# A change to a kernel

A Trainium2 kernel in raw Bass. Each change is traced through the code before it is run; then its result is given, and at the end why.

## The inputs

The reference program's inputs, by name, type and shape:

~~~text
L0_attn_x: float32 [2, 1024, 256]
L0_attn_W_in: float32 [1344, 256]
L0_attn_conv_w: float32 [768, 4]
L0_attn_dt_bias: float32 [64]
L0_attn_A_log: float32 [64]
L0_attn_D: float32 [64]
L0_attn_norm_w: float32 [512]
L0_attn_W_out: float32 [256, 512]
L0_ffn_w_gate: float32 [256, 8]
L0_ffn_w_gate_up: float32 [8, 256, 256]
L0_ffn_w_down: float32 [8, 128, 256]
L0_ffn_w_sh_gate_up: float32 [256, 1024]
L0_ffn_w_sh_down: float32 [512, 256]
L1_attn_w_qkv: float32 [768, 256]
L1_attn_b_qkv: float32 [768]
L1_attn_w_out: float32 [256, 256]
L1_attn_b_out: float32 [256]
L1_ffn_w1: float32 [1024, 256]
L1_ffn_b1: float32 [1024]
L1_ffn_w2: float32 [256, 1024]
L1_ffn_b2: float32 [256]
L2_attn_ln_scale: float32 [256]
L2_attn_ln_bias: float32 [256]
L2_attn_mix_k: float32 [256]
L2_attn_mix_v: float32 [256]
L2_attn_mix_r: float32 [256]
L2_attn_time_first: float32 [256]
L2_attn_time_decay: float32 [256]
L2_attn_Wk: float32 [256, 256]
L2_attn_Wv: float32 [256, 256]
L2_attn_Wr: float32 [256, 256]
L2_attn_Wo: float32 [256, 256]
L2_ffn_wq_gate: int32 [704, 256]
L2_ffn_s_gate: float32 [704]
L2_ffn_wq_up: int32 [704, 256]
L2_ffn_s_up: float32 [704]
L2_ffn_wq_down: int32 [256, 704]
L2_ffn_s_down: float32 [256]
L3_attn_ln1_g: float32 [256]
L3_attn_ln1_b: float32 [256]
L3_attn_ln2_g: float32 [256]
L3_attn_ln2_b: float32 [256]
L3_attn_tm_g: float32 [256]
L3_attn_tm_b: float32 [256]
L3_attn_time_decay: float32 [256]
L3_attn_time_first: float32 [256]
L3_attn_Wk: float32 [256, 256]
L3_attn_Wv: float32 [256, 256]
L3_attn_Wr: float32 [256, 256]
L3_attn_Wo: float32 [256, 256]
L3_attn_bo: float32 [256]
L3_attn_cm_g: float32 [256]
L3_attn_cm_b: float32 [256]
L3_attn_Wck: float32 [256, 1024]
L3_attn_Wcv: float32 [1024, 256]
L3_attn_Wcr: float32 [256, 256]
L3_ffn_router_weight: float32 [8, 256]
L3_ffn_router_bias: float32 [8]
L3_ffn_gate_up_proj: float32 [8, 256, 512]
L3_ffn_gate_up_proj_bias: float32 [8, 512]
L3_ffn_down_proj: float32 [8, 256, 256]
L3_ffn_down_proj_bias: float32 [8, 256]
~~~

## The kernel

This version passes the check below. Parts that the changes do not touch are left out, as marked.

~~~python
from contextlib import ExitStack
import concourse.bass as bass
from concourse import mybir
from concourse.alu_op_type import AluOpType as ALU
F32 = mybir.dt.float32
BF16 = mybir.dt.bfloat16
I32 = mybir.dt.int32
U32 = mybir.dt.uint32
ACT = mybir.ActivationFunctionType
AX = mybir.AxisListType
P = 128
BATCH, SEQ, DIM = 2, 1024, 256
TOKENS = BATCH * SEQ
TILES = TOKENS // P
GROUP = 512
GT = GROUP // P
HALVES = SEQ // GROUP
DK = DIM // P
HID, HEADS, HEAD_P, STATE, CONV_K = 512, 64, 8, 128, 4
CONV_BLK = (HID + 2 * STATE) // P
Z_BLK = HID // P
D_IN = 2 * HID + 2 * STATE + HEADS
N_EXP = 8
SHARED = 4
# ... lines 25 to 43 left out
Q_BLK = -(-QH // P)
# ... lines 45 to 48 left out
    def __init__(self, sem, per, credit=0, base=0):
        self.sem, self.per, self.credit, self.base = sem, per, credit, base
    def grant(self, eng):
        eng.sem_inc(self.sem, self.credit)
    def done(self, trip, n=None):
        n = self.per - 1 if n is None else n
        return self.base + self.credit + trip * self.per + n + 1
# ... lines 56 to 61 left out
    def wait_room(self, pe, trip, n):
        pe.wait_ge(self.freed.sem, self.freed.room(trip, n))
    def wait_filled(self, eng, trip, n):
        eng.wait_ge(self.filled.sem, self.filled.done(trip, n))
# ... lines 66 to 70 left out
def layer0(nc, mem, ctx, io):
    sb, ps, sem = mem.scoped(ctx, "l0")
    BLK = 32
# ... lines 74 to 79 stand in the diff
    w, moe = mem.l0, mem.moe
    before = sb("before", [P, 1, P])
    after = sb("after", [P, P])
# ... lines 83 to 87 left out
    xa = sb("xa", [P, TILES, DIM])
# ... lines 89 to 110 left out
    until = sb("until", [P, NB - 1, P])
# ... lines 112 to 125 left out
    owner = sb("owner", [P, MOE_TILES], I32)
# ... lines 127 to 131 left out
    fill = flat[:, 0:P].rearrange("p (e t) -> p e t", e=N_EXP)
# ... lines 133 to 137 left out
    tables = [wide[:, (8 + i) * P:(9 + i) * P] for i in range(8)]
    lg, rank, chosen, first = [t.rearrange("p (t e) -> p t e", e=N_EXP) for t in tables[0:4]]
# ... lines 140 to 147 stand in the diff
    hmT = [xa[:, 4, i * P:(i + 1) * P] for i in range(2)]
    oe = [xa[:, 14 + i, :] for i in range(2)]
# ... lines 150 to 167 stand in the diff
                names += [("down", g, 2 * u - 2), ("down", g, 2 * u - 1)]
        for c in range(NCH):
            for k in range(PIECES):
                for f in steps_at.get((g, c, k), []):
                    names += tile_jobs(f)
                if c == 0 and k % 2 == 1:
                    names.append(("down", g, 2 * SHARED - 2 + k // 2))
                if (c, k) == (NCH - 1, 1) and g + 1 < GROUPS:
                    names += [("xT", g + 1, i) for i in range(DK)]
    order = [(n, 4 + i % 3) for i, n in enumerate(names)]
# ... lines 178 to 184 stand in the diff
            order += [(("near", g, c), 0), (("state", g, c), 1), (("far", g, c), 1), (("y", g, c), 2), (("tok", g, c), 3)]
            if (g % HALVES, c) != (HALVES - 1, NCH - 1):
                order.append((("next", g, c), 3))
    jobs = Jobs(mem, banks, 1, order)
# ... lines 189 to 195 left out
    pre_ready = Event(sem("l0_pre_ready"), CONV_BLK)
    z_ready = Event(sem("l0_z_ready"), Z_BLK)
    conv_ready = Event(sem("l0_conv_ready"), CONV_BLK)
    xbc_ready = Event(sem("l0_xbc_ready"), CONV_BLK)
    silu_ready = Event(sem("l0_silu_ready"), SHARED)
    hid_ready = Event(sem("l0_hid_ready"), SHARED, credit=2)
# ... lines 202 to 208 left out
    bc_landed = [sem(f"l0_bc_landed{k}") for k in range(PIECES)]
    dd_ready = Event(sem("l0_dd_ready"), NCH * PIECES)
# ... lines 211 to 215 left out
    e_ready = Event(sem("l0_e_ready"), NCH * PIECES)
    m_ready = Event(sem("l0_m_ready"), NCH * PIECES)
    strip_done = Event(sem("l0_strip_done"), NCH * PIECES, credit=PIECES)
# ... lines 219 to 233 left out
    xgT_ready = Event(moe.xgT_ready, MOE_TILES)
    s_ready = Event(moe.s_ready, MOE_TILES)
    h_ready = Event(moe.h_ready, MOE_TILES)
    hT_ready = Event(moe.hT_ready, MOE_TILES)
    oe_ready = Event(moe.oe_ready, MOE_TILES)
    added = Event(moe.added, TILES)
    slots_in, slots_out = mem.slots_in, mem.slots_out
    block = ctx.enter_context(nc.Block())
    @block.sync
    def _(sp):
# ... lines 244 to 249 left out
        sp.dma_start(mem.cols[:, :], io["cols"]).then_inc(mem.col_ready, 16)
        sp.dma_start(w.sh_gate_up, io["w_sh_gate_up"].rearrange("(k p) n -> p k n", p=P)).then_inc(w.ffn_sem, 16)
        sp.dma_start(w.down[:, 0:SHARED, :], io["w_sh_down"].rearrange("(e p) n -> p e n", p=P)).then_inc(w.ffn_sem, 16)
# ... lines 253 to 260 left out
        sp.dma_start(w.gate_up,
                     io["w_gate_up"].rearrange("(ek p) f -> p ek f", p=P)).then_inc(w.moe_sem, 16)
        sp.dma_start(w.down[:, SHARED:, :], io["w_down"].rearrange("(e p) n -> p e n", p=P)).then_inc(w.moe_sem, 16)
# ... lines 264 to 274 left out
        def tile_step(f):
# ... lines 276 to 279 left out
            if 0 <= i < MOE_TILES:
                sp.wait_ge(oe_ready.sem, oe_ready.done(0, i))
                sp.dma_start(slots_out[i * P:(i + 1) * P, :], oe[i % 2]).then_inc(moe.oe_out[i % 2], 16)
        for g in range(GROUPS):
# ... lines 284 to 287 left out
            sp.wait_ge(lc_out, 16 * PIECES * (g + 1))
# ... lines 289 to 293 left out
            for c in range(NCH):
                if (g, c) == places[0][0:2]:
                    sp.wait_ge(moe.scattered, 16 * TOP_K * TILES)
# ... lines 297 to 303 left out
        jobs.wait_filled(sp, 0, ("gu", MOE_TILES - 1))
        sp.dma_start(l1.w2, io["w2T"].rearrange("(k p) n -> p k n", p=P)).then_inc(l1.sem, 16)
        jobs.wait_filled(sp, 0, ("in", GROUPS - 1, CONV_BLK + Z_BLK - 1))
        sp.dma_start(l1.w1, io["w1T"].rearrange("(k p) n -> p k n", p=P)).then_inc(l1.sem, 16)
    @block.tensor
    def _(pe):
        def mm(out, lhsT, rhs, start=True, stop=True, **kw):
            return nc.tensor.matmul(out, lhsT, rhs, start=start, stop=stop, **kw)
# ... lines 312 to 327 left out
        def in_proj(g, j):
            c0 = HID + j * P if j < CONV_BLK else (j - CONV_BLK) * P
            jobs.wait_room(pe, 0, ("in", g, j))
            for k in range(DK):
                last = mm(jobs.bank(("in", g, j)), w.win[:, k, c0:c0 + P], xnT[:, k, :], k == 0, k == DK - 1)
            jobs.fill(last, ("in", g, j))
        def sums(g):
            a_all = a[:, g * GT:(g + 1) * GT, :].rearrange("p c h -> p (c h)")
            jobs.wait_room(pe, 0, ("sums", g))
            mm(jobs.bank(("sums", g))[:, 0:256], within[:, :, :].rearrange("p q i -> p (q i)"), a_all)
            jobs.fill(mm(jobs.bank(("sums", g))[:, 256:512], before[:, 0, :], a_all), ("sums", g))
            jobs.wait_room(pe, 0, ("since", g))
            mm(jobs.bank(("since", g))[:, 0:256], until[:, 0, :], a_all)
            jobs.fill(mm(jobs.bank(("since", g))[:, 256:512], until[:, 1, :], a_all), ("since", g))
            jobs.wait_room(pe, 0, ("until", g))
            mm(jobs.bank(("until", g))[:, 0:256], until[:, 2, :], a_all)
            jobs.fill(mm(jobs.bank(("until", g))[:, 256:512], after[:, :], a_all), ("until", g))
            jobs.wait_room(pe, 0, ("all", g))
            jobs.fill(mm(jobs.bank(("all", g))[:, 0:256], ones[:, 0:P], a_all), ("all", g))
        def unit(g, u):
            for i, half in ((0, "gate"), (1, "up")):
                jobs.wait_room(pe, 0, (half, g, u))
                for k in range(DK):
                    last = mm(jobs.bank((half, g, u)), w.gu(u, k, i), xnT[:, k, :], k == 0, k == DK - 1)
                jobs.fill(last, (half, g, u))
        def down(g, n):
            u, t0 = n // 2, 2 * (n % 2)
            jobs.wait_room(pe, 0, ("down", g, n))
            pe.wait_ge(hid_ready.sem, hid_ready.done(g, u))
            for i in range(2):
                last = mm(jobs.bank(("down", g, n))[:, DIM * i:DIM * (i + 1)],
# ... lines 359 to 388 stand in the diff
                for k in range(DK):
# ... lines 390 to 395 stand in the diff
                last = nc.tensor.transpose(jobs.bank(("tok", g, c))[:, k * P:(k + 1) * P],
                                           xbc[:, k, c * P:(c + 1) * P], ident[:, :])
            jobs.fill(last, ("tok", g, c))
        def b_and_cb(g, c):
# ... lines 400 to 402 left out
            nc.tensor.transpose(bank[:, 0:P], xbc[:, 4, tok], ident[:, :])
            mm(bank[:, P:2 * P], xbc[:, 4, tok], xbc[:, 5, tok])
            for q in range(NB):
                part = slice(c * P + q * BLK, c * P + (q + 1) * BLK)
# ... lines 407 to 423 left out
        def near(g, c, k):
            n = c * PIECES + k
            if k == 0:
                pe.wait_ge(xp_ready.sem, xp_ready.done(g, c))
                jobs.wait_room(pe, 0, ("near", g, c))
            pe.wait_ge(m_ready.sem, m_ready.done(g, n))
            bank = jobs.bank(("near", g, c))
            for i in range(PH):
                h = k * PH + i
                last = mm(bank[32 * (h % 4):32 * (h % 4) + 32, (h // 4) * BLK:(h // 4 + 1) * BLK],
                          xp[:, h, :], e[:, k, i, :], skip_group_check=True)
            last.then_inc(strip_done.sem, 1)
# ... lines 436 to 449 left out
        def out_proj(g, c):
            if (g, c) == (0, 0):
                pe.wait_ge(wn_ready.sem, 1)
            pe.wait_ge(yg_ready.sem, yg_ready.done(g, c))
            pe.wait_ge(ysq_ready.sem, ysq_ready.done(g, c))
            jobs.wait_room(pe, 0, ("out", g, c))
            bank = jobs.bank(("out", g, c))
            for k in range(Z_BLK):
                mm(bank[:, 256:257], ysq[:, k, :], ones[:, 0:1], k == 0, k == Z_BLK - 1)
            for k in range(Z_BLK):
                last = mm(bank[:, 0:DIM], yg[:, k, :], w.out[:, k, :], k == 0, k == Z_BLK - 1)
            jobs.fill(last, ("out", g, c))
# ... lines 462 to 468 left out
        for g in range(1, GROUPS):
            for j in blocks[g - 1]:
                in_proj(0, j)
            pe.wait_ge(xa_ready.sem, xa_ready.done(0, g))
            turn_rows("early", g, xa[:, g * GT:(g + 1) * GT, :])
            side(g, xnT2)
        in_proj(0, CONV_BLK + Z_BLK - 1)
# ... lines 476 to 478 left out
        mm(jobs.bank("counts")[:, 0:P], prior, every)
# ... lines 480 to 490 stand in the diff
                if u == SHARED - 1:
# ... lines 492 to 495 left out
                if u > 0:
                    down(g, 2 * u - 2)
                    down(g, 2 * u - 1)
            for c in range(NCH):
                from_before(g, c)
                for k in range(PIECES):
# ... lines 502 to 506 left out
                    if c == 0 and k % 2 == 1:
                        down(g, 2 * SHARED - 2 + k // 2)
                    if k == 2 and c + 1 < NCH:
                        b_and_cb(g, c + 1)
                    if k == 3 and c > 0:
                        out_proj(g, c - 1)
                    if (c, k) == (NCH - 1, 1) and g + 1 < GROUPS:
# ... lines 514 to 520 stand in the diff
            jobs.wait_filled(act, 0, (name, g, 1))
            nc.scalar.activation(dst[:, 1, :], jobs.bank((name, g, 1)), ACT.Copy).then_inc(xnT_act.sem, 1)
            jobs.free(act.drain(), (name, g, 1))
        def in_proj(g, j):
            jobs.wait_filled(act, 0, ("in", g, j))
            if j < CONV_BLK:
                if j == 0 and g > 0:
                    act.wait_ge(conv_ready.sem, conv_ready.done(g - 1))
                nc.scalar.activation(pre[:, j, CONV_K - 1:], jobs.bank(("in", g, j)), ACT.Copy).then_inc(
                    pre_ready.sem, 1)
            else:
                if j == CONV_BLK and g > 0:
                    act.wait_ge(yg_ready.sem, yg_ready.done(g - 1))
                nc.scalar.activation(zs[:, j - CONV_BLK, :], jobs.bank(("in", g, j)), ACT.Silu).then_inc(
                    z_ready.sem, 1)
            jobs.free(act.drain(), ("in", g, j))
        def block_sums(g):
            jobs.wait_filled(act, 0, ("all", g))
            jobs.wait_filled(act, 0, ("sums", g))
            bank = jobs.bank(("sums", g))
            nc.scalar.activation(lc[:, :, :].rearrange("p c h -> p (c h)"), bank[:, 0:256], ACT.Copy).then_inc(
# ... lines 542 to 544 left out
            jobs.free(act.drain(), ("sums", g))
            for i, part in enumerate(("since", "until")):
                jobs.wait_filled(act, 0, (part, g))
                last = nc.scalar.activation(decay[:, 2 * i:2 * i + 2, :, :].rearrange("p s c h -> p (s c h)"),
                                            jobs.bank((part, g)), ACT.Exp)
                jobs.free(act.drain(), (part, g))
# ... lines 551 to 553 left out
            jobs.free(act.drain(), ("all", g))
# ... lines 555 to 571 left out
        def exps(g, c, k):
            n = c * PIECES + k
            part = bc[:, k, :, :]
            act.wait_ge(dd_ready.sem, dd_ready.done(g, n))
            nc.scalar.activation(part, part, ACT.Relu, scale=-1.0)
            act.drain()
            act.wait_ge(strip_done.sem, strip_done.room(g, n))
# ... lines 579 to 584 stand in the diff
                if i >= 2:
                    act.wait_ge(h_ready.sem, h_ready.done(0, i - 2))
                nc.scalar.activation(tanh[:, i % 2, :], jobs.bank(("gu", i))[:, 0:P], ACT.Tanh, scale=0.5).then_inc(
                    s_ready.sem, 1)
            if 0 <= f - 3 < MOE_TILES:
                i = f - 3
                jobs.wait_filled(act, 0, ("dn", i))
                if i >= 2:
# ... lines 593 to 605 stand in the diff
        act.wait_ge(mem.l0_row_ready, 16)
        nc.scalar.activation(exp_a[:, :], row("A_log"), ACT.Exp).then_inc(expa_ready.sem, 1)
        turned("xT", 0, xnT)
        blocks = ((0, 1, 2), (3, 4, 5), (6, 7, 8))
        for g in range(1, GROUPS):
            for j in blocks[g - 1]:
                in_proj(0, j)
# ... lines 613 to 615 left out
        in_proj(0, CONV_BLK + Z_BLK - 1)
# ... lines 617 to 620 left out
        act.drain()
        nc.scalar.activation(a[:, :, :], a[:, :, :], ACT.Ln, bias=1.0).then_inc(soft_ready.sem, 1)
# ... lines 623 to 631 stand in the diff
                if u < SHARED - 1:
                    conv_silu(g, 2 * u)
                    conv_silu(g, 2 * u + 1)
            act.wait_ge(hid_ready.sem, hid_ready.done(g, SHARED - 1))
# ... lines 636 to 638 left out
            for k in range(PIECES):
                exps(g, 0, k)
            for c in range(NCH):
# ... lines 642 to 648 left out
                act.wait_ge(strip_done.sem, strip_done.done(g, (c + 1) * PIECES - 1))
# ... lines 650 to 652 left out
                nc.scalar.activation(yd[:, :, :].rearrange("p a i -> p (a i)"), jobs.bank(("near", g, c)),
                                     ACT.Copy).then_inc(yd_ready.sem, 1)
                jobs.free(act.drain(), ("near", g, c))
                for f in steps_at.get((g, c, PIECES - 1), []):
                    tile_step(f)
# ... lines 658 to 664 stand in the diff
        nc.gpsimd.memset(mem.lower[:, :, :], 1.0)
        nc.gpsimd.memset(mem.ones[:, :], 1.0)
        nc.gpsimd.memset(mem.ident[:, :], 0.0)
        pool.drain()
        nc.gpsimd.affine_select(out=mem.ident[:, :], in_=mem.ident[:, :], compare_op=ALU.not_equal, fill=1.0,
# ... lines 670 to 710 left out
        pool.wait_ge(mem.col_ready, 16)
# ... lines 712 to 744 left out
        def scatter(t):
            if t == 0:
                pool.wait_ge(moe.slots_ready, 1)
                pool.wait_ge(cleared, 16 * CLEARS)
            for i in range(TOP_K):
                nc.gpsimd.indirect_dma_start(slots_in, bass.IndirectOffsetOnAxis(slot_u[:, i, t:t + 1], 0),
                                             xa[:, t, :], None).then_inc(moe.scattered, 16)
        def fetch(t):
            if t == 0:
# ... lines 754 to 789 stand in the diff
    def _(dve):
        def down_add(g, n):
            t0 = g * GT + 2 * (n % 2)
            dve.drain()
            jobs.wait_filled(dve, 0, ("down", g, n))
            xt = x[:, t0:t0 + 2, :].rearrange("p t d -> p (t d)")
            jobs.free(nc.vector.tensor_tensor(xt, jobs.bank(("down", g, n)), xt, ALU.add), ("down", g, n))
        def out_stats(g, c):
            jobs.wait_filled(dve, 0, ("out", g, c))
            nc.vector.tensor_scalar(yr[:, 0:1], jobs.bank(("out", g, c))[:, 256:257], 1.0 / HID, 1e-5, ALU.mult,
                                    ALU.add).then_inc(ssq_ready.sem, 1)
        def out_add(g, c):
            dve.drain()
            dve.wait_ge(yr_ready.sem, yr_ready.done(g, c))
            xt = x[:, g * GT + c, :]
            jobs.free(nc.vector.scalar_tensor_tensor(out=xt, in0=jobs.bank(("out", g, c))[:, 0:DIM], scalar=yr[:, 1:2],
                                                     in1=xt, op0=ALU.mult, op1=ALU.add), ("out", g, c))
# ... lines 807 to 916 left out
        def conv(g, j):
            dve.wait_ge(pre_ready.sem, pre_ready.done(g, j))
            nc.vector.tensor_scalar(xbc[:, j, :], pre[:, j, 0:GROUP], col("conv_w", j * CONV_K), None, ALU.mult)
            for i in range(1, CONV_K):
                dve.drain()
                nc.vector.scalar_tensor_tensor(out=xbc[:, j, :], in0=pre[:, j, i:i + GROUP],
                                               scalar=col("conv_w", j * CONV_K + i), in1=xbc[:, j, :],
                                               op0=ALU.mult, op1=ALU.add)
            if g % HALVES == HALVES - 1:
                nc.vector.memset(pre[:, j, 0:CONV_K - 1], 0.0)
            else:
                nc.vector.tensor_copy(pre[:, j, 0:CONV_K - 1], pre[:, j, GROUP:])
            dve.drain().then_inc(conv_ready.sem, 1)
# ... lines 930 to 956 left out
        def near(g, c, k):
            n = c * PIECES + k
            dve.wait_ge(e_ready.sem, e_ready.done(g, n))
            nc.vector.tensor_tensor(e[:, k, :, :], e[:, k, :, :], spread(cbd[:, :], 1, PH),
                                    ALU.mult).then_inc(m_ready.sem, 1)
        def from_state(g, c):
            jobs.wait_filled(dve, 0, ("state", g, c))
# ... lines 964 to 969 stand in the diff
            if c == 0:
# ... lines 971 to 995 left out
        def tile_step(f):
            if 0 <= f - 1 < MOE_TILES:
                i = f - 1
                dve.wait_ge(s_ready.sem, s_ready.done(0, i))
                if i >= 2:
                    jobs.wait_filled(dve, 0, ("th", i - 2))
# ... lines 1002 to 1005 left out
                nc.vector.scalar_tensor_tensor(out=hm[i % 2], in0=hm[i % 2], scalar=0.5, in1=bank[:, P:2 * P],
                                               op0=ALU.mult, op1=ALU.mult).then_inc(h_ready.sem, 1)
                jobs.free(dve.drain(), ("gu", i))
            if 0 <= f - 2 < MOE_TILES:
                i = f - 2
                jobs.wait_filled(dve, 0, ("th", i))
                if i >= 2:
                    jobs.wait_filled(dve, 0, ("dn", i - 2))
# ... lines 1014 to 1023 stand in the diff
        jobs.grant(dve)
# ... lines 1025 to 1033 left out
        normalise(0, xa).then_inc(xa_ready.sem, 1)
# ... lines 1035 to 1037 left out
        turned("xT", 0, xnT)
        dve.wait_ge(mem.l0_row_ready, 16)
# ... lines 1040 to 1051 stand in the diff
        route()
        for q in range(NB):
            rows = slice(q * BLK, (q + 1) * BLK)
            nc.vector.tensor_copy(diag[rows, :], before[rows, 0, rows])
            nc.vector.tensor_copy(turn[:, q, :].rearrange("p (s e) -> p s e", s=4),
# ... lines 1057 to 1068 stand in the diff
                    down_add(g, 2 * u - 2)
                    down_add(g, 2 * u - 1)
                if u == SHARED - 2:
# ... lines 1072 to 1095 stand in the diff
                    take_xs(g, c + 1)
                elif g + 1 < GROUPS:
                    turned("xT", g + 1, xnT)
# ... lines 1099 to 1104 stand in the diff
                    if g == 0:
                        dve.wait_ge(moe.scattered, 16 * TOP_K * TILES)
                    else:
                        jobs.wait_filled(dve, 0, ("xT", g, DK - 1))
# ... lines 1109 to 1127 stand in the diff
        self.banks, self.place = banks, {}
        uses = {}
        for job, b in order:
            self.place[job] = (b, uses.get(b, 0))
            uses[b] = uses.get(b, 0) + 1
# ... lines 1133 to 1141 left out
    def bank(self, job):
        return self.banks[:, self.place[job][0], :]
    def wait_room(self, pe, trip, job):
        b, n = self.place[job]
        pe.wait_ge(self.freed[b].sem, self.freed[b].room(trip, n))
    def fill(self, last, job):
        last.then_inc(self.filled[self.place[job][0]].sem, 1)
    def wait_filled(self, eng, trip, job):
        b, n = self.place[job]
        eng.wait_ge(self.filled[b].sem, self.filled[b].done(trip, n))
    def free(self, last, job):
        last.then_inc(self.freed[self.place[job][0]].sem, 1)
HB_TILES = SEQ // P
FFN_BLK = 8
BIT_EPS = 1e-8
def layer1(nc, mem, ctx, io):
    sb, ps, sem = mem.scoped(ctx, "l1")
    x, ident, ones, col, row, w = mem.x, mem.ident, mem.ones, mem.col, mem.row, mem.l1
# ... lines 1160 to 1181 left out
    order = []
# ... lines 1183 to 1200 left out
    jobs = Jobs(mem, banks, BATCH, order)
# ... lines 1202 to 1209 left out
    h_ready = Event(sem("l1_h_ready"), FFN_BLK * HALVES)
# ... lines 1211 to 1225 left out
        def mm(out, lhsT, rhs, start=True, stop=True):
            return nc.tensor.matmul(out, lhsT, rhs, start=start, stop=stop)
# ... lines 1228 to 1322 left out
        for i, part in enumerate((w.w1, w.w2)):
# ... lines 1324 to 1385 left out
        for part in (w2.gate, w2.up):
# ... lines 1387 to 1503 left out
def layer2(nc, mem, ctx, io):
    sb, ps, sem = mem.scoped(ctx, "l2")
    x, ident, ones, col, row, w = mem.x, mem.ident, mem.ones, mem.col, mem.row, mem.l2
# ... lines 1507 to 1516 left out
    part = sb("part", [P, DK, GROUP])
# ... lines 1518 to 1546 left out
    jobs = Jobs(mem, banks, 1, [(n, i % 8) for i, n in enumerate(names)])
# ... lines 1548 to 1561 left out
    h_ready = Event(sem("l2_h_ready"), Q_BLK, credit=2)
# ... lines 1563 to 1569 left out
    def _(pe):
        def mm(out, lhsT, rhs, start=True, stop=True):
            return nc.tensor.matmul(out, lhsT, rhs, start=start, stop=stop)
# ... lines 1573 to 1595 left out
        def down(g):
# ... lines 1597 to 1699 left out
    def _(dve):
# ... lines 1701 to 1753 left out
        def add(name, g):
            if name == "down":
                dve.wait_ge(skip_added.sem, skip_added.done(g))
            for t in range(GT // 2):
                jobs.wait_filled(dve, 0, (name, g, t))
                xt = x[:, g * GT + 2 * t:g * GT + 2 * t + 2, :]
                last = nc.vector.tensor_tensor(xt, xt, jobs.bank((name, g, t)).rearrange(
                    "p (t d) -> p t d", t=2), ALU.add)
                jobs.free(last, (name, g, t))
            dve.drain()
# ... lines 1764 to 1803 left out
        def sums(g):
            dve.wait_ge(kvr_ready.sem, kvr_ready.done(g))
            dve.wait_ge(exp_ready.sem, exp_ready.done(g, 1))
            nc.vector.tensor_tensor(c2v[:, :, :], c2[:, :, :], vv[:, :, :], ALU.mult)
            for k in range(DK):
                nc.vector.tensor_tensor_scan(den[:, k, 1:], c1[:, k, :], c2[:, k, :], initial=den[:, k, 0:1],
                                             op0=ALU.mult, op1=ALU.add)
            dve.drain()
            for k in range(DK):
                nc.vector.tensor_tensor_scan(num[:, k, 1:], c1[:, k, :], c2v[:, k, :], initial=num[:, k, 0:1],
                                             op0=ALU.mult, op1=ALU.add)
            dve.drain()
# ... lines 1816 to 1886 left out
        last = groups - 1
# ... lines 1888 to 1896 left out
GROUPS = TOKENS // GROUP
TOP_K = 2
MOE_TILES = (TOP_K * TOKENS - N_EXP) // P + N_EXP
# ... lines 1900 to 1914 left out
def layer3(nc, mem, ctx, io, out):
    sb, ps, sem = mem.scoped(ctx, "l3")
    x, ident, ones, col, row, w = mem.x, mem.ident, mem.ones, mem.col, mem.row, mem.l3
# ... lines 1918 to 1953 left out
    owner = sb("owner", [P, MOE_TILES], I32)
# ... lines 1955 to 1957 left out
    xgT = [dead[:, 3, :].rearrange("p (k t) -> p k t", k=DK), w.spare[:, 0, :].rearrange("p (k t) -> p k t", k=DK)]
# ... lines 1959 to 1970 left out
    got = [flat[:, i, :] for i in range(4)] + [dead[:, i, :] for i in range(4)]
    PAIRS = len(got) // TOP_K
# ... lines 1973 to 2016 left out
    jobs = Jobs(mem, banks, 1, [(n, i % 8) for i, n in enumerate(names)])
# ... lines 2018 to 2033 left out
    owner_ready = sem("l3_owner_ready")
# ... lines 2035 to 2041 stand in the diff
    h_ready = Event(moe.h_ready, MOE_TILES, base=MOE_TILES)
    hT_ready = Event(moe.hT_ready, MOE_TILES, base=MOE_TILES)
    oe_ready = Event(moe.oe_ready, MOE_TILES, base=MOE_TILES)
    added = Event(moe.added, TILES, base=TILES)
# ... lines 2046 to 2054 left out
    def _(sp):
# ... lines 2056 to 2065 left out
        sp.wait_ge(moe.scattered, scattered_base + 16 * TOP_K * TILES)
        for i in range(3):
            load(i)
        for i in range(MOE_TILES + 2):
            if i + 3 < MOE_TILES:
                jobs.wait_filled(sp, 0, ("tx", i))
                load(i + 3)
            if i >= 2:
                n = i - 2
                sp.wait_ge(oe_ready.sem, oe_ready.done(0, n))
                sp.dma_start(mem.slots_out[n * P:(n + 1) * P, :], oe[n % 2]).then_inc(moe.oe_out[n % 2], 16)
        out_d = out.rearrange("(g t p) d -> g p t d", p=P, t=GT)
        for g in range(GROUPS):
            sp.wait_ge(added.sem, added.done(0, (g + 1) * GT - 1))
# ... lines 2080 to 2082 left out
    def _(pe):
        def mm(out, lhsT, rhs, start=True, stop=True):
            return nc.tensor.matmul(out, lhsT, rhs, start=start, stop=stop)
# ... lines 2086 to 2111 left out
        def tx(i):
            pe.wait_ge(moe.xg_landed[i % 3], xg_base + 16 * (i // 3 + 1))
            jobs.wait_room(pe, 0, ("tx", i))
            for k in range(DK):
                last = nc.tensor.transpose(jobs.bank(("tx", i))[:, k * P:(k + 1) * P], xg[i % 3][:, k * P:(k + 1) * P],
                                           ident[:, :])
            jobs.fill(last, ("tx", i))
        expert = {}
        def gu(i):
# ... lines 2121 to 2132 left out
        def th(i):
# ... lines 2134 to 2136 left out
                last = nc.tensor.transpose(jobs.bank(("th", i))[:, k * P:(k + 1) * P], u_[:, i % 2, k * P:(k + 1) * P],
                                           ident[:, :])
            jobs.fill(last, ("th", i))
        def dn(i):
# ... lines 2141 to 2221 left out
    def _(act):
# ... lines 2223 to 2250 left out
        def tx(i):
# ... lines 2252 to 2260 left out
        def th(i):
# ... lines 2262 to 2267 left out
        def dn(i):
# ... lines 2269 to 2271 left out
            nc.scalar.activation(oe[i % 2], jobs.bank(("dn", i))[:, 0:DIM], ACT.Copy).then_inc(oe_ready.sem, 1)
# ... lines 2273 to 2308 left out
    def _(pool):
# ... lines 2310 to 2332 left out
        def scatter(g):
            if g == 0:
                pool.wait_ge(moe.slots_ready, 2)
            for t in range(2 * g, 2 * g + 2):
                for i in range(TOP_K):
                    nc.gpsimd.indirect_dma_start(mem.slots_in, bass.IndirectOffsetOnAxis(slot_u[:, i, t:t + 1], 0),
                                                 xn[:, t, :], None).then_inc(moe.scattered, 16)
        def fetch(t):
            if t == 0:
                for i in range(2):
                    pool.wait_ge(moe.oe_out[i], oe_base[i] + 16 * ((MOE_TILES - i + 1) // 2))
                pool.wait_ge(h_ready.sem, h_ready.done(0))
            if t >= PAIRS:
                pool.wait_ge(added.sem, added.done(0, t - PAIRS))
            for i in range(TOP_K):
                nc.gpsimd.indirect_dma_start(got[TOP_K * (t % PAIRS) + i], None, mem.slots_out,
                                             bass.IndirectOffsetOnAxis(slot_u[:, i, t:t + 1], 0)).then_inc(
                    moe.fetched[t % PAIRS], 16)
# ... lines 2351 to 2356 left out
    def _(dve):
# ... lines 2358 to 2482 left out
        def gu(i):
# ... lines 2484 to 2589 left out
        def add(t):
            dve.wait_ge(moe.fetched[t % PAIRS], fetched_base + 16 * TOP_K * (t // PAIRS + 1))
            for i in range(TOP_K):
                last = nc.vector.scalar_tensor_tensor(out=x[:, t, :], in0=got[TOP_K * (t % PAIRS) + i],
                                                      scalar=share[:, i, t:t + 1], in1=x[:, t, :],
                                                      op0=ALU.mult, op1=ALU.add)
                if i + 1 < TOP_K:
                    dve.drain()
            last.then_inc(added.sem, 1)
# ... lines 2599 to 2611 left out
class Taker:
    def __init__(self, region):
        self.region, self.at = region, 0
    def __call__(self, blocks, width):
        part = self.region[:, self.at:self.at + blocks * width]
        self.at += blocks * width
        return part.rearrange("p (a b) -> p a b", a=blocks)
class Memory(Named):
# ... lines 2620 to 2627 left out
        def sem(name):
            return self.ctx.enter_context(nc.semaphore(name))
        return sb, ps, sem
    def after_l0(self):
        sb, _, sem = self.scoped(self.ctx, "mid")
# ... lines 2633 to 2639 left out
        w.down = take(Q_BLK, DIM)
        w.sem = sem("w_l2")
        w = self.l3 = Named()
        w.sem, w.loads = sem("w_l3"), 9
        take = Taker(self.region_a)
        w.gate_up = take(N_EXP * DK, 2 * I_BLK * P)
        w.down = take(N_EXP * I_BLK, DIM)
# ... lines 2647 to 2652 left out
    def load_l2(self, sp, io):
        w = self.l2
        sp.dma_start(self.rows[:, :], io["rows"].broadcast_to([P, N_ROWS])).then_inc(self.row_ready, 16)
        for part, name in ((w.gate, "wq_gateT"), (w.up, "wq_upT")):
            sp.dma_start(part.bitcast(I32), io[name].rearrange("(k p) n -> p k n", p=P)).then_inc(w.sem, 16)
        full = (Q_BLK - 1) * P
        down = w.down.bitcast(I32)
        sp.dma_start(down[:, 0:Q_BLK - 1, :], io["wq_downT"][0:full, :].rearrange("(k p) n -> p k n", p=P)).then_inc(
            w.sem, 16)
        sp.dma_start(down[0:QH - full, Q_BLK - 1, :], io["wq_downT"][full:QH, :]).then_inc(w.sem, 16)
        for part, name in ((w.k, "l2_Wk"), (w.v, "l2_Wv"), (w.r, "l2_Wr"), (w.o, "l2_Wo")):
            sp.dma_start(part, io[name].rearrange("(k p) n -> p k n", p=P)).then_inc(w.sem, 16)
    def load_l3a(self, sp, io):
        w = self.l3
        for part, name in ((w.gate_up, "l3_gate_up"), (w.down, "l3_down"), (w.router, "l3_router")):
            sp.dma_start(part, io[name].rearrange("(k p) n -> p k n", p=P)).then_inc(w.sem, 16)
    def load_l3b(self, sp, io):
        w = self.l3
        for part, name in ((w.v, "l3_Wv"), (w.r, "l3_Wr"), (w.o, "l3_Wo"), (w.cr, "l3_Wcr"), (w.ck, "l3_Wck"),
                           (w.cv, "l3_Wcv")):
            sp.dma_start(part, io[name].rearrange("(k p) n -> p k n", p=P)).then_inc(w.sem, 16)
# ... lines 2674 to 2682 left out
def start_up(mem):
    sb, _, sem = mem.scoped(mem.ctx, "all")
    mem.x = sb("x", [P, TILES, DIM])
    mem.ident = sb("ident", [P, P])
    mem.ones = sb("ones", [P, P])
    mem.neg_half = sb("neg_half", [P, TILES])
    mem.lower = sb("lower", [P, N_EXP, N_EXP])
    mem.cols = sb("cols", [P, N_COLS])
    mem.l0_rows = sb("l0_rows", [P, N_L0_ROWS])
    mem.x_ready, mem.col_ready = sem("x_ready"), sem("col_ready")
    mem.l0_row_ready, mem.row_ready = sem("l0_row_ready"), sem("row_ready")
    mem.moments_ready, mem.rstd_ready = sem("moments_ready"), sem("rstd_ready")
    mem.const_ready, mem.n_const = sem("const_ready"), 1
    mem.psum_filled = [sem(f"psum_filled{b}") for b in range(8)]
    mem.psum_freed = [sem(f"psum_freed{b}") for b in range(8)]
    mem.filled_base, mem.freed_base = [0] * 8, [0] * 8
    moe = mem.moe = Named()
    moe.slots_ready, moe.scattered = sem("moe_slots_ready"), sem("moe_scattered")
    moe.xg_landed = [sem(f"moe_xg_landed{i}") for i in range(3)]
# ... lines 2702 to 2708 stand in the diff
    mem.region_b = sb("region_b", [P, 6144])
# ... lines 2710 to 2712 left out
    w.gate_up = take(N_EXP * DK, 256)
    w.sh_gate_up = take(DK, 1024)
    w.down = take(L0_UNITS, DIM)
    w.out = take(Z_BLK, DIM)
# ... lines 2717 to 2720 left out
    mem.l0_e = take(4, 512).rearrange("p a (h i) -> p a h i", h=16)
    mem.l0_bc = take(4, 512).rearrange("p a (i h) -> p a i h", h=16)
# ... lines 2723 to 2725 left out
    l1.sem = sem("w_l1")
    w.in_sem, w.gate_sem, w.ffn_sem, w.out_sem = sem("w_in"), sem("w_gate"), sem("w_ffn"), sem("w_out")
    w.moe_sem = sem("w_moe")
    def gu(u, k, i):
# ... lines 2730 to 2733 left out
    w.gu = gu
def build(nc, io, out):
    with ExitStack() as whole:
        mem = Memory(nc, whole)
# ... lines 2738 to 2746 left out
def lay_out(v):
# ... lines 2748 to 2756 left out
    conv = v["L0_attn_conv_w"].reshape(CONV_BLK, P, CONV_K).transpose(1, 0, 2).reshape(P, -1)
# ... lines 2758 to 2775 left out
    gate_up = v["L3_ffn_gate_up_proj"]
# ... lines 2777 to 2795 left out
def kernel(**inputs):
# ... lines 2797 to 2805 left out
    got = run_bass_kernel_spmd(nc, [arrays], core_ids=[0])
    return got.results[0]["out"].reshape(BATCH, SEQ, DIM)
~~~

## The check

Each version is built for the chip and then run in the instruction-level simulator with its race detector on. The run must end, and the outputs must be finite and agree with the reference within bounds. A version can fail by a data race, a semaphore race, a deadlock, NaN or inf, wrong values, a read of memory that it has not written, or a refusal by the build. The simulator fills memory that was never written with NaN and refuses most reads of bytes that still belong to an earlier tile.

## Change 1, to the kernel above

~~~diff
--- before.py
+++ after.py
@@ -74,6 +74,7 @@
     NB = P // BLK
     PIECES, PH = 4, HEADS // 4
     NCH = GT
+    EARLY_CONVS = 5
     SIDE = HEADS + N_EXP
     x, ident, ones = mem.x, mem.ident, mem.ones
     col, row = mem.col, mem.l0_row
@@ -140,8 +141,8 @@
     prior = tables[4]
     count, upto, restart = [t.rearrange("p (e t) -> p e t", e=N_EXP) for t in tables[5:8]]
     xn = xa[:, 0:GT, :]
-    got = [xa[:, i, :] for i in range(8)]
-    PAIRS = len(got) // TOP_K
+    got = [xa[:, i, :] for i in range(TILES)]
+    got += [w.gate_up[:, N_EXP + i, :] for i in range(N_EXP)] + [w.down[:, SHARED + i, :] for i in range(N_EXP)]
     xg = [xa[:, 8 + i, :] for i in range(3)]
     xgT = [xa[:, 11 + i, :].rearrange("p (k t) -> p k t", k=DK) for i in range(2)]
     hm = [xa[:, 13, i * P:(i + 1) * P] for i in range(2)]
@@ -150,18 +151,19 @@
     lc_d = nc.dram_tensor("l0_lc_rows", (GROUPS, PIECES, GT, P * PH), F32).ap()
     banks = ps("l0_banks", [P, 8, GROUP])
     STEPS = MOE_TILES + 3
-    places = [(g, c, k) for g in range(GROUPS - 1) for c in range(NCH) for k in range(PIECES) if (g, c) >= (0, 2)]
-    places = sorted(places + [places[-1], places[-3]])
+    places = [(g, c, k) for g in range(GROUPS - 1) for c in range(NCH) for k in range(PIECES) if (g, c) >= (0, 3)]
+    places = sorted(places + [places[4 * i + 6] for i in range(STEPS - len(places))])
     assert len(places) == STEPS
     steps_at = {}
     for f, place in enumerate(places):
         steps_at.setdefault(place, []).append(f)
     def tile_jobs(f):
-        back = (("gu", f - 1), ("th", f - 2), ("dn", f - 3), ("tx", f))
+        back = (("tx", f), ("gu", f - 1), ("dn", f - 3), ("th", f - 2))
         return [(job, i) for job, i in back if 0 <= i < MOE_TILES]
     names = [("xT", 0, k) for k in range(DK)]
     for g in range(GROUPS):
         names += [("in", g, j) for j in range(CONV_BLK + Z_BLK)]
+        names.insert(len(names) - (CONV_BLK + Z_BLK - 1 if g > 0 else 0), ("sums", g))
         for u in range(SHARED):
             names += [("gate", g, u), ("up", g, u)]
             if u > 0:
@@ -178,7 +180,7 @@
     order += [(("early", g, k), k) for g in range(1, GROUPS) for k in range(DK)]
     order += [("counts", 2)] + [(("side", g), 7) for g in range(GROUPS)]
     for g in range(GROUPS):
-        order += [(("sums", g), 7), (("since", g), 3), (("until", g), 2), (("all", g), 1)]
+        order += [(("since", g), 3), (("until", g), 2), (("all", g), 1)]
         order += [(("bc", g, 0), 7), (("bc", g, 1), 7), (("bc", g, 2), 7), (("out", g, 0), 7), (("bc", g, 3), 7)]
         order += [(("out", g, c), 7) for c in range(1, NCH)]
         for c in range(NCH):
@@ -359,30 +361,10 @@
                           hT[:, u, (t0 + i) * P:(t0 + i + 1) * P], w.down[:, u, :])
             jobs.fill(last, ("down", g, n))
         expert = {}
+        def owner_of(i):
+            if i < MOE_TILES:
+                expert[i] = pe.value_load(owner[0:1, i:i + 1], min_val=0, max_val=N_EXP - 1)
         def tile_step(f):
-            if 0 <= f - 1 < MOE_TILES:
-                i = f - 1
-                if i == 0:
-                    pe.wait_ge(w.moe_sem, 32)
-                n = expert[i] = pe.value_load(owner[0:1, i:i + 1], min_val=0, max_val=N_EXP - 1)
-                jobs.wait_room(pe, 0, ("gu", i))
-                pe.wait_ge(xgT_ready.sem, xgT_ready.done(0, i))
-                for k in range(DK):
-                    part = w.gate_up[:, bass.ds(n * DK + k, 1), :]
-                    last = mm(jobs.bank(("gu", i))[:, 0:2 * P], xgT[i % 2][:, k, :], part.rearrange("p a n -> p (a n)"),
-                              k == 0, k == DK - 1)
-                jobs.fill(last, ("gu", i))
-            if 0 <= f - 2 < MOE_TILES:
-                i = f - 2
-                pe.wait_ge(h_ready.sem, h_ready.done(0, i))
-                jobs.wait_room(pe, 0, ("th", i))
-                jobs.fill(nc.tensor.transpose(jobs.bank(("th", i))[:, 0:P], hm[i % 2], ident[:, :]), ("th", i))
-            if 0 <= f - 3 < MOE_TILES:
-                i = f - 3
-                jobs.wait_room(pe, 0, ("dn", i))
-                pe.wait_ge(hT_ready.sem, hT_ready.done(0, i))
-                part = w.down[:, bass.ds(expert[i] + SHARED, 1), :]
-                jobs.fill(mm(jobs.bank(("dn", i))[:, 0:DIM], hmT[i % 2], part.rearrange("p a n -> p (a n)")), ("dn", i))
             if f < MOE_TILES:
                 pe.wait_ge(moe.xg_landed[f % 3], 16 * (f // 3 + 1))
                 jobs.wait_room(pe, 0, ("tx", f))
@@ -390,6 +372,31 @@
                     last = nc.tensor.transpose(jobs.bank(("tx", f))[:, k * P:(k + 1) * P],
                                                xg[f % 3][:, k * P:(k + 1) * P], ident[:, :])
                 jobs.fill(last, ("tx", f))
+                if f == 0:
+                    owner_of(0)
+            if 0 <= f - 1 < MOE_TILES:
+                i = f - 1
+                if i == 0:
+                    pe.wait_ge(w.moe_sem, 32)
+                jobs.wait_room(pe, 0, ("gu", i))
+                pe.wait_ge(xgT_ready.sem, xgT_ready.done(0, i))
+                for k in range(DK):
+                    part = w.gate_up[:, bass.ds(expert[i] * DK + k, 1), :]
+                    last = mm(jobs.bank(("gu", i))[:, 0:2 * P], xgT[i % 2][:, k, :], part.rearrange("p a n -> p (a n)"),
+                              k == 0, k == DK - 1)
+                jobs.fill(last, ("gu", i))
+                owner_of(i + 1)
+            if 0 <= f - 3 < MOE_TILES:
+                i = f - 3
+                jobs.wait_room(pe, 0, ("dn", i))
+                pe.wait_ge(hT_ready.sem, hT_ready.done(0, i))
+                part = w.down[:, bass.ds(expert[i] + SHARED, 1), :]
+                jobs.fill(mm(jobs.bank(("dn", i))[:, 0:DIM], hmT[i % 2], part.rearrange("p a n -> p (a n)")), ("dn", i))
+            if 0 <= f - 2 < MOE_TILES:
+                i = f - 2
+                pe.wait_ge(h_ready.sem, h_ready.done(0, i))
+                jobs.wait_room(pe, 0, ("th", i))
+                jobs.fill(nc.tensor.transpose(jobs.bank(("th", i))[:, 0:P], hm[i % 2], ident[:, :]), ("th", i))
         def by_tokens(g, c):
             jobs.wait_room(pe, 0, ("tok", g, c))
             for k in range(Z_BLK):
@@ -480,11 +487,14 @@
         jobs.fill(mm(jobs.bank("counts")[:, P:2 * P], ones[:, 0:P], every), "counts")
         pe.wait_ge(a_ready.sem, 1)
         for g in range(GROUPS):
-            sums(g)
             if g > 0:
                 pe.wait_ge(xnT_dve.sem, xnT_dve.done(0, GROUPS - 1 + g))
                 pe.wait_ge(xnT_act.sem, xnT_act.done(0, GROUPS - 1 + g))
-                for j in range(CONV_BLK + Z_BLK):
+                in_proj(g, 0)
+            sums(g)
+            if g > 0:
+                out_proj(g - 1, NCH - 1)
+                for j in range(1, CONV_BLK + Z_BLK):
                     in_proj(g, j)
             pe.wait_ge(w.ffn_sem, 16 * 2)
             for u in range(SHARED):
@@ -514,7 +524,7 @@
                         pe.wait_ge(xn_ready.sem, xn_ready.done(0, g))
                         turn_rows("xT", g + 1, xn)
                 assemble(g, c)
-            out_proj(g, NCH - 1)
+        out_proj(GROUPS - 1, NCH - 1)
     @block.scalar
     def _(act):
         def turned(name, g, dst):
@@ -579,6 +589,13 @@
             nc.scalar.activation(e[:, k, :, :], part.rearrange("p i h -> p h i"),
                                  ACT.Exp, scale=-1.0).then_inc(e_ready.sem, 1)
         def tile_step(f):
+            if f < MOE_TILES:
+                jobs.wait_filled(act, 0, ("tx", f))
+                if f >= 2:
+                    jobs.wait_filled(act, 0, ("gu", f - 2))
+                nc.scalar.activation(xgT[f % 2].rearrange("p k t -> p (k t)"), jobs.bank(("tx", f))[:, 0:DIM],
+                                     ACT.Copy).then_inc(xgT_ready.sem, 1)
+                jobs.free(act.drain(), ("tx", f))
             if 0 <= f - 1 < MOE_TILES:
                 i = f - 1
                 jobs.wait_filled(act, 0, ("gu", i))
@@ -593,13 +610,6 @@
                     act.wait_ge(moe.oe_out[i % 2], 16 * (i // 2))
                 nc.scalar.activation(oe[i % 2], jobs.bank(("dn", i))[:, 0:DIM], ACT.Copy).then_inc(oe_ready.sem, 1)
                 jobs.free(act.drain(), ("dn", i))
-            if f < MOE_TILES:
-                jobs.wait_filled(act, 0, ("tx", f))
-                if f >= 2:
-                    jobs.wait_filled(act, 0, ("gu", f - 2))
-                nc.scalar.activation(xgT[f % 2].rearrange("p k t -> p (k t)"), jobs.bank(("tx", f))[:, 0:DIM],
-                                     ACT.Copy).then_inc(xgT_ready.sem, 1)
-                jobs.free(act.drain(), ("tx", f))
         def square(g, c):
             act.wait_ge(yg_ready.sem, yg_ready.done(g, c))
             nc.scalar.activation(ysq[:, :, :], yg[:, :, :], ACT.Square).then_inc(ysq_ready.sem, 1)
@@ -623,9 +633,12 @@
         act.wait_ge(ranked.sem, 1)
         nc.scalar.activation(lg[:, :, :], lg[:, :, :], ACT.Exp).then_inc(lg_exp.sem, 1)
         for g in range(GROUPS):
+            if g > 0:
+                in_proj(g, 0)
+                square(g - 1, NCH - 1)
             block_sums(g)
             if g > 0:
-                for j in range(CONV_BLK + Z_BLK):
+                for j in range(1, CONV_BLK + Z_BLK):
                     in_proj(g, j)
             for u in range(SHARED):
                 gate(g, u)
@@ -658,7 +671,8 @@
                 if c + 1 < NCH:
                     place(g, c + 1)
                     exps(g, c + 1, PIECES - 1)
-                square(g, c)
+                    square(g, c)
+        square(GROUPS - 1, NCH - 1)
     @block.gpsimd
     def _(pool):
         nc.gpsimd.memset(mem.neg_half[:, :], -0.5)
@@ -754,36 +768,37 @@
                 for i in range(2):
                     pool.wait_ge(moe.oe_out[i], 16 * ((MOE_TILES - i + 1) // 2))
                 jobs.wait_filled(pool, 0, ("xT", GROUPS - 1, DK - 1))
-            if t >= PAIRS:
-                pool.wait_ge(added.sem, added.done(0, t - PAIRS))
             for i in range(TOP_K):
-                nc.gpsimd.indirect_dma_start(got[TOP_K * (t % PAIRS) + i], None, slots_out,
+                nc.gpsimd.indirect_dma_start(got[TOP_K * t + i], None, slots_out,
                                              bass.IndirectOffsetOnAxis(slot_u[:, i, t:t + 1], 0)).then_inc(
-                    moe.fetched[t % PAIRS], 16)
+                    moe.fetched[t], 16)
+        late = {0: ((8, 9), (10, 11)), 1: ((12, 13), (14, 15))}
         for g in range(GROUPS):
+            if g == 0:
+                for t in range(2 * GT):
+                    scatter(t)
             if g == GROUPS - 1:
                 for t in range(2 * GT):
                     fetch(t)
-            if g == 0:
-                for t in range(2 * GT):
-                    scatter(t)
             differences(g, 0)
+            if g == GROUPS - 1:
+                for t in range(2 * GT, 3 * GT):
+                    fetch(t)
             weigh(g, 0)
-            if g == 0:
-                for t in range(2 * GT, 3 * GT):
-                    scatter(t)
             for c in range(NCH):
+                ahead, behind = late.get(c, ((), ())) if g == 0 else ((), ())
                 if c + 1 < NCH:
                     differences(g, c + 1)
+                    for t in ahead:
+                        scatter(t)
                     weigh(g, c + 1)
                 if c > 0:
                     out_scale(g, c - 1)
                 gate(g, c)
-                if (g, c) == (0, 0):
-                    for t in range(3 * GT, 4 * GT):
-                        scatter(t)
+                for t in behind:
+                    scatter(t)
                 if g == GROUPS - 1:
-                    for t in range(2 * GT + 2 * c, 2 * GT + 2 * c + 2):
+                    for t in ((12, 13), (14,), (15,), ())[c]:
                         fetch(t)
             out_scale(g, NCH - 1)
     @block.vector
@@ -964,6 +979,7 @@
             nc.vector.tensor_tensor(by_head(yoff[:, :]), by_head(jobs.bank(("state", g, c))),
                                     spread(reach[:, 1, c, :], 2, HEAD_P), ALU.mult)
             jobs.free(dve.drain(), ("state", g, c))
+        def next_state(g, c):
             if (g % HALVES, c) == (HALVES - 1, NCH - 1):
                 nc.vector.memset(st[:, :], 0.0).then_inc(state_ready.sem, 1)
                 return
@@ -1014,10 +1030,10 @@
                 nc.vector.tensor_copy(hmT[i % 2], jobs.bank(("th", i))[:, 0:P]).then_inc(hT_ready.sem, 1)
                 jobs.free(dve.drain(), ("th", i))
         def add(t):
-            dve.wait_ge(moe.fetched[t % PAIRS], 16 * TOP_K * (t // PAIRS + 1))
+            dve.wait_ge(moe.fetched[t], 16 * TOP_K)
             for i in range(TOP_K):
                 dve.drain()
-                last = nc.vector.scalar_tensor_tensor(out=x[:, t, :], in0=got[TOP_K * (t % PAIRS) + i],
+                last = nc.vector.scalar_tensor_tensor(out=x[:, t, :], in0=got[TOP_K * t + i],
                                                       scalar=share[:, i, t:t + 1], in1=x[:, t, :],
                                                       op0=ALU.mult, op1=ALU.add)
             last.then_inc(added.sem, 1)
@@ -1040,12 +1056,15 @@
         for n in range(1, GROUPS):
             normalise(n, xa[:, n * GT:(n + 1) * GT, :]).then_inc(xa_ready.sem, 1)
         side(0)
+        dve.wait_ge(mem.col_ready, 16)
         for n in range(1, GROUPS):
             if n > 1:
                 jobs.wait_filled(dve, 0, ("side", n - 1))
             turned("early", n, xnT2)
             if n > 1:
                 side(n - 1)
+            for j in range(2 * n - 2, min(2 * n, EARLY_CONVS)):
+                conv(0, j)
         side(GROUPS - 1)
         dve.wait_ge(mem.const_ready, mem.n_const)
         dve.wait_ge(mask_ready.sem, 1)
@@ -1057,12 +1076,13 @@
                                   ident[:, :].rearrange("p (s r e) -> p s r e", s=4, r=NB)[:, :, q, :])
         step_sizes()
         dispatch()
-        dve.wait_ge(mem.col_ready, 16)
         for g in range(GROUPS):
-            for j in range(CONV_BLK):
+            for j in range(EARLY_CONVS if g == 0 else 0, CONV_BLK):
                 conv(g, j)
-                if g == GROUPS - 1:
-                    add(j)
+                if g > 0 and j == 0:
+                    out_stats(g - 1, NCH - 1)
+                if g > 0 and j == 1:
+                    out_add(g - 1, NCH - 1)
             for u in range(SHARED):
                 hidden(g, u)
                 if u > 0:
@@ -1072,24 +1092,29 @@
                     dve.wait_ge(xbc_ready.sem, xbc_ready.done(g))
                     take_xs(g, 0)
                     take_cb(g, 0)
-            if g == GROUPS - 1:
-                add(CONV_BLK)
-                add(CONV_BLK + 1)
             dve.wait_ge(decay_ready.sem, decay_ready.done(g, 0))
             for c in range(NCH):
-                near(g, c, 0)
-                if c > 0:
+                if c == 0:
+                    from_state(g, c)
+                    near(g, c, 0)
+                else:
+                    near(g, c, 0)
                     take_y(g, c - 1)
-                from_state(g, c)
+                    from_state(g, c)
+                next_state(g, c)
                 near(g, c, 1)
                 for f in steps_at.get((g, c, 0), []):
                     tile_step(f)
+                if g == GROUPS - 1:
+                    add(4 * c + 0)
                 if c > 1:
                     out_add(g, c - 2)
                 from_chunk(g, c)
                 near(g, c, 2)
                 for f in steps_at.get((g, c, 1), []):
                     tile_step(f)
+                if g == GROUPS - 1:
+                    add(4 * c + 1)
                 if c == 0:
                     down_add(g, 2 * SHARED - 2)
                 if c + 1 < NCH:
@@ -1099,6 +1124,8 @@
                 near(g, c, 3)
                 for f in steps_at.get((g, c, 2), []):
                     tile_step(f)
+                if g == GROUPS - 1:
+                    add(4 * c + 2)
                 if c + 1 < NCH:
                     take_cb(g, c + 1)
                 if c == NCH - 2 and g + 1 < GROUPS:
@@ -1109,19 +1136,16 @@
                     normalise(g + 1, xn).then_inc(xn_ready.sem, 1)
                 for f in steps_at.get((g, c, 3), []):
                     tile_step(f)
+                if g == GROUPS - 1:
+                    add(4 * c + 3)
                 if c == 0:
                     down_add(g, 2 * SHARED - 1)
                 if c > 0:
                     out_stats(g, c - 1)
-                if g == GROUPS - 1 and c > 0:
-                    add(2 * GT + 2 * c - 2)
-                    add(2 * GT + 2 * c - 1)
             take_y(g, NCH - 1)
             out_add(g, NCH - 2)
-            out_stats(g, NCH - 1)
-            out_add(g, NCH - 1)
-        add(TILES - 2)
-        add(TILES - 1)
+        out_stats(GROUPS - 1, NCH - 1)
+        out_add(GROUPS - 1, NCH - 1)
         dve.drain()
 class Jobs:
     def __init__(self, mem, banks, trips, order):
@@ -2035,7 +2059,7 @@
     bias_moved, bias_split = sem("l3_bias_moved"), sem("l3_bias_split")
     moe = mem.moe
     xg_base, oe_base = 16 * (MOE_TILES // 3), [16 * ((MOE_TILES - i + 1) // 2) for i in range(2)]
-    scattered_base, fetched_base = 16 * TOP_K * TILES, 16 * TOP_K * (TILES // PAIRS)
+    scattered_base, fetched_base = 16 * TOP_K * TILES, 16 * TOP_K
     xgT_ready = Event(moe.xgT_ready, MOE_TILES, base=MOE_TILES)
     g_ready = Event(sem("l3_g_ready"), MOE_TILES)
     s_ready = Event(moe.s_ready, MOE_TILES, base=MOE_TILES)
@@ -2702,7 +2726,7 @@
     moe.xgT_ready, moe.s_ready = sem("moe_xgT_ready"), sem("moe_s_ready")
     moe.h_ready, moe.hT_ready = sem("moe_h_ready"), sem("moe_hT_ready")
     moe.oe_ready, moe.oe_out = sem("moe_oe_ready"), [sem(f"moe_oe_out{i}") for i in range(2)]
-    moe.fetched, moe.added = [sem(f"moe_fetched{i}") for i in range(4)], sem("moe_added")
+    moe.fetched, moe.added = [sem(f"moe_fetched{t}") for t in range(TILES)], sem("moe_added")
     mem.slots_in = mem.nc.dram_tensor("slots_in", (MOE_TILES * P, DIM), F32).ap()
     mem.slots_out = mem.nc.dram_tensor("slots_out", (MOE_TILES * P, DIM), F32).ap()
     mem.region_a = sb("region_a", [P, 13088])
~~~

### Trace

1. The hunks in order.
   - `EARLY_CONVS = 5` is new.
   - `got` grows to 16 rows of `xa`, 8 of `w.gate_up` and 8 of `w.down`. `PAIRS` goes from layer 0.
   - `places` starts at (0,3) with six repeats. `tile_jobs` becomes tx, gu, dn, th.
   - `("sums", g)` moves from bank 7 into the bank 4-6 rotation.
   - PE: `owner_of`, a new tile order, `in_proj(g, 0)` before `sums(g)`, `out_proj(g-1, 3)` after it.
   - ACT: tx first in `tile_step`; `square(g-1, 3)` after `in_proj(g, 0)`.
   - Pool: `added` wait gone, one `fetched` semaphore per tile, scatters and fetches moved.
   - DVE: `from_state` split, `add` spread over group 3, five convs moved to the prologue, last `out_stats`/`out_add` deferred.
   - Layer 3: `fetched_base`. Start-up: 16 `fetched` semaphores.

2. Counts. TILES = 16, GROUPS = 4, MOE_TILES = 4088//128 + 8 = 39, STEPS = 42. Places from (0,3) number 4 + 16 + 16 = 36. Six repeats at indices 6, 10, 14, 18, 22, 26 are (1,0,2), (1,1,2), (1,2,2), (1,3,2), (2,0,2), (2,1,2). The sum is 42 and the assert holds. f = 41 falls at (2,3,3), so dn(38) is issued before group 3.

3. `got` has 32 entries and the highest index is 2*15+1 = 31. All are [P, 256]. Who still owns those bytes at group 3? Tiles 0-7 take xa 0-15, now including xg (8-10), xgT (11, 12), hm (13) and oe (14, 15). `fetch(0)` waits for `moe.oe_out[i]` at 16*20 and 16*19, so every output DMA has landed. Each follows `oe_ready`, then dn(i) on PE, which follows gu(i), th(i) and tx(i). Matmuls complete in program order by the Trainium skill's TensorE page, so the reads of xg, xgT, hm, hmT and expert weights are over. xa 0-3 is covered by the wait on ("xT", 3, 1).

4. Does an l1 load hit the new buffers? `l1.w2` is loaded after gu(38), `l1.w1` after in(3,9). Their takers are left out. `got` skips `w.gate_up` rows 0-7 and starts at row 8, and touches only expert rows 4-11 of `w.down`. The shared rows 0-3, still read in group 3, are untouched. No printed line shows an overlap.

5. Semaphores. Each `fetched[t]` receives two increments of 16, and `add(t)` waits for 32, the full total, as the skill's DMA page requires. Layer 3 uses `fetched[t % PAIRS]` with base 16*TOP_K = 32, which is what `fetched[0..3]` hold. `added` still gets 16 increments, matching base=TILES. Closed.

6. Fetch order: 0-7, 8-11, then 12, 13 at c=0, 14 at c=1, 15 at c=2. DVE adds 4c..4c+3 in chunk c. `add(15)` is at c=3, k=3. Pool reaches fetch(15) after `gate(3,2)`, which needs `take_y(3,2)`, placed on DVE at the start of c=3, before `add(12)`. No cycle. Each `add` opens with `dve.drain()`, as do `out_add` and `down_add`, so the read-modify-writes of x are separated.

7. Scatters: 0-7, then 8-11 at c=0 and 12-15 at c=1, all sixteen once. SP waits for 512 at (0,3); DVE waits for it before overwriting `xn` at c=2. Scatters 14 and 15 follow `gate(0,1)`, which needs `take_y(0,1)` at the start of DVE's c=2, earlier than that wait. xg, oe and hm are written only after SP's wait. Closed.

8. Bank order. For g = 0, sums is appended after in(0,9), and PE issues `sums(0)` after `in_proj(0, 9)`. For g > 0 the insert at len-9 lands between in(g,0) and in(g,1), as PE does. Bank 7: out(g,3) precedes bc(g+1,0) in `order`, and PE issues it before the next group's blocks. Tile order on PE is tx, gu, dn, th, equal to `tile_jobs`.

9. Tile-step waits. PE step f: gu(f-1) needs xgT from ACT step f-1; dn(f-3) and th(f-2) need DVE step f-1. Four jobs in three banks put th(f-2) in the bank of tx(f), unless other jobs intervene, freed by ACT in step f. ACT step f first waits for tx(f) and gu(f-2), both already issued. DVE step f needs `s_ready(f-1)`, th(f-3), th(f-2) and dn(f-4). No cycle within a step. At f = 0 `owner_of(0)` follows the `xg_landed[0]` wait, and `owner_of(i + 1)` precedes gu(i+1). The 39th is guarded by `if i < MOE_TILES`.

10. Doubled step at (1,0,2): PE step f+1 needs DVE step f, which follows `take_xs(1,1)` and `near(1,0,3)`. `take_cb` comes after the steps on DVE and `b_and_cb` after them on PE, consistent. Where PE issues `by_tokens(g, c+1)` is left out.

11. Group boundary. PE in(1,0) needs xnT and room in its bank. ACT in_proj(1,0) waits `conv_ready.done(0)`, then `square(0,3)` waits yg_ready(0,3), then `block_sums(1)`. Does `block_sums` overwrite `decay` early? `square` still precedes it, and yg(0,3) follows Pool's `weigh(0,3)`, which reads `decay`, and `take_y(0,3)`, later than DVE's reads of `reach` and `total`. PE sums(1), then out_proj(0,3). DVE conv(1,0), `out_stats(0,3)`, conv(1,1), `out_add(0,3)`: Pool's `out_scale(0,3)` is fed between the two. zs is protected by the yg_ready wait at j == CONV_BLK. No cycle.

12. Does conv(1,0) overwrite xbc still being read? It waits pre_ready, then ACT, then PE in(1,0), issued after every PE read of group 0's xbc. A Pool read of xbc in `gate` would lose the ordering that `out_add` gave; that body is left out.

13. `from_state(g,0)` now precedes `near(g,0,0)`. PE issues `from_before(g, c)` before the near pieces, and `take_y(g-1,3)` has already shown the old yoff consumed. Safe.

14. Early convs: n=1 does 0, 1; n=2 does 2, 3; n=3 does 4. Blocks (0,1,2) and (3,4,5) precede PE's early turns 1 and 2, so pre_ready is reachable. `col_ready` is now waited for first. The main loop then does only j=5 for g=0, so each conv runs once. They now run before the `const_ready` and `mask_ready` waits. Who zeroes `pre[:, j, 0:3]`, and whether xbc shares bytes with the routing scratch, is left out. This stays open, with no printed line against it.

15. Every count, bank order and wait on the printed lines closes. The riskiest new access is the fetch into xa 8-15 and the expert weights without an `added` wait, closed by `pool.wait_ge(moe.oe_out[i], 16 * ((MOE_TILES - i + 1) // 2))`. The remaining risk is the early convs' pad of `pre`, then a Pool read of xbc. The forecast is that the version passes.

Verdict before the run: it passes the check (chance of passing: 69 in 100).

### Result

The version passed the check.

## Why change 1 passed

A near version deadlocked:

~~~text
DeadlockException: Deadlock detected!
simulate(): machine quiescent with 47 timeline(s) still parked — deadlock:
  core 0 I-122: parked on SemWait { wait: SyncWait { sync_type: semaphore, id: 173, ant_name: Some("l0_lc_ready"), wait_mode: sem_ge_imm, wait_value: Some(2), wait_reg: None }, receive_overhead_ns: 0 }
  core 0 I-1270: parked on SemWait { wait: SyncWait { sync_type: semaphore, id: 121, ant_name: Some("psum_freed6"), wait_mode: sem_ge_imm, wait_value: Some(15), wait_reg: None }, receive_overhead_ns: 29 }
[cut]
~~~

From that version to this one:

~~~diff
--- before.py
+++ after.py
@@ -164,4 +164,5 @@
     for g in range(GROUPS):
         names += [("in", g, j) for j in range(CONV_BLK + Z_BLK)]
+        names.insert(len(names) - (CONV_BLK + Z_BLK - 1 if g > 0 else 0), ("sums", g))
         for u in range(SHARED):
             names += [("gate", g, u), ("up", g, u)]
@@ -180,5 +181,5 @@
     order += [("counts", 2)] + [(("side", g), 7) for g in range(GROUPS)]
     for g in range(GROUPS):
-        order += [(("sums", g), 0), (("since", g), 3), (("until", g), 2), (("all", g), 1)]
+        order += [(("since", g), 3), (("until", g), 2), (("all", g), 1)]
         order += [(("bc", g, 0), 7), (("bc", g, 1), 7), (("bc", g, 2), 7), (("out", g, 0), 7), (("bc", g, 3), 7)]
         order += [(("out", g, c), 7) for c in range(1, NCH)]
~~~

The easiest place to break was the new bank of `("sums", g)`. `wait_filled` counts every job placed in a bank, so each earlier job there must have called `jobs.fill`. `near` does not: its last matmul carries `last.then_inc(strip_done.sem, 1)`, and ACT waits on `strip_done` instead. Bank 0 holds `("near", g, c)`. In the near version `sums(0)` precedes the near jobs and fills normally. `sums(1)` comes after near(0,0) to near(0,3), four uses without a fill, so ACT's wait in `block_sums(1)` asks for four increments more than PE gives.

The message agrees. `l0_lc_ready` never reaches 2, the second group's value. The wait `psum_freed6` at 15 is likely PE at in(1,4). With one credit and base 0 that is use 14 of bank 6, index 44 of `names` in that version. It needs in(1,1) freed, which ACT does only after `block_sums(1)`.

Here `names.insert(len(names) - (CONV_BLK + Z_BLK - 1 if g > 0 else 0), ("sums", g))` moves sums into banks 4 to 6, whose printed jobs call `jobs.fill`, at PE's own issue position. Before the change bank 7 served. The rule comes from the code: `Jobs` derives the wait value from the bank's use count.

On a chip. No chip run of this version is shown, and a pass in the simulator leaves that open.

The trace in hindsight. The forecast was right. Step 8 came nearest: it matched the order of `names` with PE's issue order around in(g,0), which is needed. It compared order only and never asked whether every job in the bank increments `filled`, the count that broke the near version. The use of `gate` as waiting for `take_y` (steps 6 and 7), the old yoff being consumed (step 13) and the feed of `out_scale` (step 11) rested on left-out lines. The pass settles, for the simulator, the open doubts of steps 12 and 14: a Pool read of xbc, the pad of `pre`, and xbc against the routing scratch.

To carry over. When a job moves to another PSUM bank whose semaphore values come from use counts, check that every earlier job in that bank increments both `filled` and `freed`, besides checking the issue order.
